# A change to a kernel

A Trainium2 kernel in raw Bass. Each change is traced through the code before it is run; then its result is given, and at the end why.

## The reference

~~~python
import numpy as np
import jax
import jax.numpy as jnp
def _softmax(x, axis=-1):
    return jax.nn.softmax(x, axis=axis)
def _gelu(x):
    return jax.nn.gelu(x, approximate=True)
def _silu(x):
    return jax.nn.silu(x)
def _sigmoid(x):
    return jax.nn.sigmoid(x)
def _layernorm(x, axis=-1, eps=1e-05):
    m = jnp.mean(x, axis=axis, keepdims=True)
    v = jnp.var(x, axis=axis, keepdims=True)
    return (x - m) / jnp.sqrt(v + eps)
def _scatter_add(tgt, idx, src, axis=0):
    return tgt.at[idx].add(src)
def _segment_sum(src, seg, n):
    return jax.ops.segment_sum(src, seg, n)
kernel_name = 'mk_gnn_resnorm_d2_gnn_r16_2f83c0'
def setup_inputs(seed: int=0):
    np.random.seed(seed)
    _w = jnp.asarray
    def _rec_inputs():
        import jax
        import jax.numpy as jnp
        _gk = jax.random.key(seed)
        x = -8.776e-05 + 1 * jax.random.normal(jax.random.fold_in(_gk, 1), (2500, 128), jnp.float32)
        _s = jax.random.randint(jax.random.fold_in(_gk, 2), (40000,), 0, 2500, jnp.int32)
        _d = jax.random.randint(jax.random.fold_in(_gk, 3), (40000,), 0, 2500, jnp.int32)
        _loop = jnp.arange(2500, dtype=jnp.int32)
        src = jnp.concatenate([_s, _d, _loop])
        dst = jnp.concatenate([_d, _s, _loop])
        _o = jnp.argsort(dst, stable=True)
        src = src[_o]
        dst = dst[_o]
        edge_attr_100 = 0.000154925 + 1.00009 * jax.random.normal(jax.random.fold_in(_gk, 12), (82500, 100), jnp.float32)
        edge_weight = jax.random.uniform(jax.random.fold_in(_gk, 14), (82500,), jnp.float32, 0.0, 0.999998)
        return (x, src, dst, edge_attr_100, edge_weight)
    x, src, dst, edge_attr_100, edge_weight = _rec_inputs()
    def _L0_gnn_setup():
        import jax, jax.numpy as jnp
        import numpy as np
        N = 2500
        E = 25000
        H = 128
        F = 128
        G = 100
        L = 6
        CUTOFF = 10.0
        PI = float(np.pi)
        LOG2 = float(np.log(2.0))
        def ssp(x):
            return jax.nn.softplus(x) - LOG2
        key = jax.random.key(seed)
        ks = jax.random.split(key, 14)
        s = 0.05
        return {'z': jax.random.normal(ks[0], (N, H), dtype=jnp.float32), 'edge_index': jax.random.randint(ks[1], (2, E), 0, N), 'edge_length': jax.random.uniform(ks[2], (E,), dtype=jnp.float32), 'edge_attr': jax.random.normal(ks[3], (E, G), dtype=jnp.float32), 'mlp_w1': jax.random.normal(ks[4], (L, G, F), dtype=jnp.float32) * s, 'mlp_b1': jnp.zeros((L, F), dtype=jnp.float32), 'mlp_w2': jax.random.normal(ks[5], (L, F, F), dtype=jnp.float32) * s, 'mlp_b2': jnp.zeros((L, F), dtype=jnp.float32), 'conv_w1': jax.random.normal(ks[6], (L, H, F), dtype=jnp.float32) * s, 'conv_w2': jax.random.normal(ks[7], (L, F, H), dtype=jnp.float32) * s, 'conv_b2': jnp.zeros((L, H), dtype=jnp.float32), 'lin_w': jax.random.normal(ks[8], (L, H, H), dtype=jnp.float32) * s, 'lin_b': jnp.zeros((L, H), dtype=jnp.float32)}
    _L0_gnn_all = _L0_gnn_setup()
    _L0_gnn_in = {k: v for k, v in _L0_gnn_all.items() if k in ('mlp_w1', 'mlp_b1', 'mlp_w2', 'mlp_b2', 'conv_w1', 'conv_w2', 'conv_b2', 'lin_w', 'lin_b')}
    del _L0_gnn_all
    def _L1_gnn_setup():
        import jax, jax.numpy as jnp
        import numpy as np
        N_NODES = 3125
        N_EDGES = 50000
        D = 128
        L = 3
        key = jax.random.key(seed)
        ks = jax.random.split(key, 8)
        h = jax.random.normal(ks[0], (N_NODES, D), dtype=jnp.float32)
        src = jax.random.randint(ks[1], (N_EDGES,), 0, N_NODES, dtype=jnp.int32)
        dst = jax.random.randint(ks[2], (N_EDGES,), 0, N_NODES, dtype=jnp.int32)
        w_scale = 0.05
        W1 = jax.random.normal(ks[3], (L, D, D), dtype=jnp.float32) * w_scale
        b1 = jnp.zeros((L, D), dtype=jnp.float32)
        W2 = jax.random.normal(ks[4], (L, D, D), dtype=jnp.float32) * w_scale
        b2 = jnp.zeros((L, D), dtype=jnp.float32)
        eps = jnp.zeros((L,), dtype=jnp.float32)
        return {'h': h, 'src': src, 'dst': dst, 'W1': W1, 'b1': b1, 'W2': W2, 'b2': b2, 'eps': eps}
    _L1_gnn_all = _L1_gnn_setup()
    _L1_gnn_in = {k: v for k, v in _L1_gnn_all.items() if k in ('W1', 'b1', 'W2', 'b2', 'eps')}
    del _L1_gnn_all
    return {'x': x, 'src': src, 'dst': dst, 'edge_attr_100': edge_attr_100, 'edge_weight': edge_weight, 'L0_gnn_mlp_w1': _L0_gnn_in['mlp_w1'], 'L0_gnn_mlp_b1': _L0_gnn_in['mlp_b1'], 'L0_gnn_mlp_w2': _L0_gnn_in['mlp_w2'], 'L0_gnn_mlp_b2': _L0_gnn_in['mlp_b2'], 'L0_gnn_conv_w1': _L0_gnn_in['conv_w1'], 'L0_gnn_conv_w2': _L0_gnn_in['conv_w2'], 'L0_gnn_conv_b2': _L0_gnn_in['conv_b2'], 'L0_gnn_lin_w': _L0_gnn_in['lin_w'], 'L0_gnn_lin_b': _L0_gnn_in['lin_b'], 'L1_gnn_W1': _L1_gnn_in['W1'], 'L1_gnn_b1': _L1_gnn_in['b1'], 'L1_gnn_W2': _L1_gnn_in['W2'], 'L1_gnn_b2': _L1_gnn_in['b2'], 'L1_gnn_eps': _L1_gnn_in['eps']}
def reference(x, src, dst, edge_attr_100, edge_weight, L0_gnn_mlp_w1, L0_gnn_mlp_b1, L0_gnn_mlp_w2, L0_gnn_mlp_b2, L0_gnn_conv_w1, L0_gnn_conv_w2, L0_gnn_conv_b2, L0_gnn_lin_w, L0_gnn_lin_b, L1_gnn_W1, L1_gnn_b1, L1_gnn_W2, L1_gnn_b2, L1_gnn_eps):
    import jax
    import jax.numpy as jnp
    def _L0_gnn_ref(z, edge_index, edge_length, edge_attr, mlp_w1, mlp_b1, mlp_w2, mlp_b2, conv_w1, conv_w2, conv_b2, lin_w, lin_b):
        import jax, jax.numpy as jnp
        import numpy as np
        N = 2500
        E = 25000
        H = 128
        F = 128
        G = 100
        L = 6
        CUTOFF = 10.0
        PI = float(np.pi)
        LOG2 = float(np.log(2.0))
        def ssp(x):
            return jax.nn.softplus(x) - LOG2
        src = edge_index[0]
        dst = edge_index[1]
        C = 0.5 * (jnp.cos(edge_length * PI / CUTOFF) + 1.0)
        C = C * (edge_length <= CUTOFF) * (edge_length >= 0.0)
        h = z
        for l in range(L):
            W = ssp(edge_attr @ mlp_w1[l] + mlp_b1[l]) @ mlp_w2[l] + mlp_b2[l]
            W = W * C[:, None]
            xf = h @ conv_w1[l]
            msg = xf[src] * W
            agg = jax.ops.segment_sum(msg, dst, num_segments=N)
            x2 = agg @ conv_w2[l] + conv_b2[l]
            h = h + (ssp(x2) @ lin_w[l] + lin_b[l])
        return h
    def _L1_gnn_ref(h, src, dst, W1, b1, W2, b2, eps):
        import jax, jax.numpy as jnp
        import numpy as np
        N_NODES = 3125
        N_EDGES = 50000
        D = 128
        L = 3
        n = h.shape[0]
        for l in range(W1.shape[0]):
            agg = jax.ops.segment_sum(h[src], dst, num_segments=n)
            z = (1.0 + eps[l]) * h + agg
            hid = jnp.maximum(z @ W1[l] + b1[l], 0.0)
            h = hid @ W2[l] + b2[l]
        return h
    edge_index = jnp.stack([src, dst])
    x = _layernorm(x + _L0_gnn_ref(x, edge_index, edge_weight, edge_attr_100, L0_gnn_mlp_w1, L0_gnn_mlp_b1, L0_gnn_mlp_w2, L0_gnn_mlp_b2, L0_gnn_conv_w1, L0_gnn_conv_w2, L0_gnn_conv_b2, L0_gnn_lin_w, L0_gnn_lin_b), axis=-1)
    x = _layernorm(x + _L1_gnn_ref(x, src, dst, L1_gnn_W1, L1_gnn_b1, L1_gnn_W2, L1_gnn_b2, L1_gnn_eps), axis=-1)
    return x
_drawn_inputs = setup_inputs
def setup_inputs(seed=0):
    import zlib
    import numpy as np
    out = dict(_drawn_inputs(seed))
    spreads = {'L0_gnn_mlp_b1': (0.0, 0.1),
     'L0_gnn_mlp_b2': (0.0, 0.1),
     'L0_gnn_conv_b2': (0.0, 0.1),
     'L0_gnn_lin_b': (0.0, 0.1),
     'L1_gnn_b1': (0.0, 0.1),
     'L1_gnn_b2': (0.0, 0.1),
     'L1_gnn_eps': (0.0, 0.1)}
    factors = {}
    for name, (base, spread) in spreads.items():
        noise = np.random.default_rng([zlib.crc32(name.encode()), seed]).standard_normal(out[name].shape)
        drawn = base * np.exp(spread * noise) if base else spread * noise
        out[name] = jnp.asarray(drawn.astype(out[name].dtype))
    for name, factor in factors.items():
        out[name] = (out[name] * factor).astype(out[name].dtype)
    return out
~~~

## The kernel

This version passes the check below. Parts that the changes do not touch are left out, as marked.

~~~python
import concourse.bass as bass
from concourse import mybir
from contextlib import ExitStack
import math
P = 128
N = 2500
E = 82500
F = 128
G = 100
L0 = 6
L1 = 3
TPG = 4
GE = TPG * P
S = 6
U = 18
Q = U // S
NG = -(-E // GE)
NIT = NG // U
assert NG % U == 0 and U % S == 0
EP = NG * GE
LAST_TILES = -(-(E - (NG - 1) * GE) // P)
WIN = 32
KMAX = N // WIN + 1
CH = 512
NCH = -(-N // CH)
# ... lines 26 to 29 left out
HB = 2
BG = NG // (L0 * NIT)
# ... lines 32 to 34 left out
assert S % HB == 0 and U % HB == 0
assert BG * L0 * NIT == NG and BG == Q
COUNT_MAX = 255
# ... lines 38 to 45 stand in the diff
def gnn_program(nc, xT_d, src_d, srcc_d, dst_d, plan_d, ew_d, attr_d, edge_w_d, b2_d, first_w_d, node_w_d, gin_w_d,
                ident_d, iota_d, out_d):
    f32, i32, bf16, i16 = mybir.dt.float32, mybir.dt.int32, mybir.dt.bfloat16, mybir.dt.int16
    ACT, ALU, AX = mybir.ActivationFunctionType, mybir.AluOpType, mybir.AxisListType
    RMAX = bass.bass_isa.ReduceOp.max
    table_d = [nc.dram_tensor(f"node_table{i}", [NP, F], f32, kind="Internal").ap() for i in range(2)]
    with ExitStack() as ctx:
        def sb(name, shape, dt=f32):
            return ctx.enter_context(nc.sbuf_tensor(name, shape, dt))
        def psum(name, n):
            return [ctx.enter_context(nc.psum_tensor(f"{name}{i}", [P, 512], f32)) for i in range(n)]
        def sem(name):
            return ctx.enter_context(nc.semaphore(name))
        def slot_sems(name, n=S):
            return [sem(f"{name}{i}") for i in range(n)]
        hT = sb("hT", [P, NP])
# ... lines 62 to 68 stand in the diff
        eps_col = sb("eps_col", [P, 1])
        plan = sb("plan", [P, NG + NIT])
        early_now = sb("early_now", [P, NIT], i32)
# ... lines 72 to 82 stand in the diff
        eps1 = sb("eps1", [P, 1])
        rel = sb("rel", [P, NG * TPG])
        cut = sb("cut", [P, NG * TPG])
        base_f = sb("base_f", [P, NG])
        base_i = sb("base_i", [P, NG], i32)
# ... lines 88 to 106 left out
        rel_count = sb("rel_count", [P, BT])
        src_count = sb("src_count", [P, BT])
# ... lines 109 to 115 stand in the diff
        stage = rows[:, 0:NCH, :]
        rel_now = sb("rel_now", [P, U * TPG])
        cut_now = sb("cut_now", [P, U * TPG])
        win_now = sb("win_now", [P, WIN])
        xc = sb("xc", [P, 2, GE])
        first_w = xc[:, 1, 0:F]
        ex = sb("ex", [P, 2, GE])
        stage_one, step_one = ex[:, 0, :], ex[:, 1, :]
        lg = sb("lg", [P, 2, GE])
        hid = sb("hid", [P, 3, GE])
        msg = sb("msg", [P, 3, GE])
# ... lines 127 to 129 left out
        ps_h, ps_w, ps_a = (psum(name, 2) for name in ("ps_h", "ps_w", "ps_a"))
# ... lines 131 to 133 left out
        dst_in, first_in, plan_in, consts_in, consts_set = (sem(s) for s in
            ("dst_in", "first_in", "plan_in", "consts_in", "consts_set"))
# ... lines 136 to 149 stand in the diff
        exp_done = slot_sems("exp_")
        slices_set, win_set, count_slices = sem("slices_set"), sem("win_set"), sem("count_slices")
        tile_hot, tile_counted = slot_sems("tile_hot", TPG), slot_sems("tile_counted", TPG)
        count_added = sem("count_added")
        counts_ready = sem("counts_ready")
        hi_done, mid_done, lo_done, agg_sum, agg_in = (sem(s) for s in
            ("hi_done", "mid_done", "lo_done", "agg_sum", "agg_in"))
        proj_done, proj_copied = sem("proj_done"), sem("proj_copied")
        n_prod1, n_clamp, n_exp, n_act, n_ssp, n_prod2 = (sem(s) for s in
            ("n_prod1", "n_clamp", "n_exp", "n_act", "n_ssp", "n_prod2"))
        turned, staged, rest_done = sem("turned"), sem("staged"), sem("rest_done")
        out_prod, out_copied = sem("out_prod"), sem("out_copied")
        half_step = sem("half_step")
        HALF_PROD1, HALF_CLAMP, HALF_EXP, HALF_ACT, HALF_SSP, HALF_PROD2, HALF_H, HALF_PROJ, HALF_COPIED = range(1, 10)
        x_in, h_kept = sem("x_in"), sem("h_kept")
        h_done, agg_clear, z_done = sem("h_done"), sem("agg_clear"), sem("z_done")
        ln_sum, ln_mean, ln_dev, ln_sq, ln_var, ln_newton, ln_log, ln_inv, ln_done, ln_keep = (sem(s) for s in
            ("ln_sum", "ln_mean", "ln_dev", "ln_sq", "ln_var", "ln_newton", "ln_log", "ln_inv", "ln_done", "ln_keep"))
        out_done = sem("out_done")
        gate = sem("gate")
        table_rows = [t.rearrange("(c j p) f -> c p j f", j=CH // P, p=P) for t in table_d]
        def load_passes(eng):
            eng.wait_ge(ready, 1)
            return eng.value_load(passes[0:1, 0:1], min_val=1, max_val=KMAX)
        class Uses:
# ... lines 175 to 181 left out
            def wait(self, sems, u):
                self.eng.wait_ge(sems[u % S], self.value(u))
            def wait_count(self, sem, j):
                self.eng.wait_ge(sem, self.value(j * S))
            def wait_dma(self, sems, u, dmas=1):
                self.eng.wait_ge(sems[u % S], self.value(u, 16 * dmas, 0))
        def wait_rows(eng, done, it, u):
# ... lines 189 to 195 left out
            eng.wait_ge(rows_in[u % S], eng.snap(value + landed))
        def half_steps(layer, step_a, sem_b, before=0):
# ... lines 198 to 203 left out
        def load_early(eng, it, least=0):
            return eng.value_load(early_now[0:1, bass.ds(it, 1)], min_val=least, max_val=NCH - 1)
# ... lines 206 to 215 stand in the diff
            sp.dma_start(dst_i, dst_d).then_inc(dst_in, 16)
            sp.dma_start(first_w, first_w_d).then_inc(first_in, 16)
# ... lines 218 to 221 left out
            def edge_weights(layer):
                sp.dma_start(edge_w[:, :], edge_w_d[bass.ds(layer, 1)].rearrange("a p t -> (a p) t")
                             ).then_inc(edge_w_in, 16)
                sp.dma_start(b2_row[:, :], b2_d[bass.ds(layer, 1)].rearrange("a p t -> (a p) t")
                             ).then_inc(edge_w_in, 16)
# ... lines 227 to 229 left out
            def edge_loads(layer, with_attr):
                with sp.Fori(0, K) as k:
                    with sp.Fori(0, NIT) as it:
                        uses = Uses(sp, layer * (K * NIT) + k * NIT + it)
                        for u in range(U):
                            g = it * U + u
                            uses.wait(msg_done, u - S)
                            sp.dma_start(idx[:, u % S, :], src_d[bass.ds(g, 1)].rearrange("a p t -> (a p) t")
                                         ).then_inc(idx_in[u % S], 16)
                            if with_attr:
                                uses.wait(mm1_done, u - S)
                                sp.dma_start(attr[:, u % S, :], attr_d[bass.ds(g, 1)].rearrange("a p t -> (a p) t")
                                             ).then_inc(attr_in[u % S], 16)
            with sp.Fori(0, L0) as layer:
                edge_loads(layer, True)
                with sp.If(layer < L0 - 1):
                    sp.wait_ge(add_done[(U - 1) % S], (layer + 1) * (K * (NIT * Q)) + 1)
                    edge_weights(layer + 1)
            sp.wait_ge(add_done[(U - 1) % S], L0 * (K * (NIT * Q)) + 1)
# ... lines 249 to 252 left out
            with sp.Fori(0, L1) as g:
# ... lines 254 to 256 left out
                with sp.If(most > COUNT_MAX):
                    edge_loads(L0 + g, False)
        @block.gpsimd
# ... lines 260 to 266 stand in the diff
            pool.memset(scratch[:, CLEAR_DVE:CLEAR_POOL], 0.0).then_inc(pool_cleared, 1)
            pool.wait_ge(pre, 3)
# ... lines 269 to 272 left out
            def gather(layer, tables, half):
                pool.wait_ge(table_in, tables * (16 * NCH))
                pool.sem_inc(gate, 1)
                with pool.Fori(0, K) as k:
                    with pool.Fori(0, NIT) as it:
                        uses = Uses(pool, layer * (K * NIT) + k * NIT + it)
                        for u in range(U):
                            uses.wait_dma(idx_in, u)
                            uses.wait(msg_done, u - S)
# ... lines 282 to 303 left out
        def _(pe):
            for s in mm1_done + mm2_done + agg_done + tile_counted:
                pe.sem_inc(s, 1)
            def project(c, m, copied):
                pe.wait_ge(proj_copied, copied)
                for j in range(CH // P):
                    mm = pe.matmul(ps_t[c % 2][:, j * P:(j + 1) * P], hT[:, c * CH + j * P:c * CH + (j + 1) * P],
                                   m, start=True, stop=True)
                mm.then_inc(proj_done, 1)
            pe.wait_ge(first_in, 32)
# ... lines 314 to 320 stand in the diff
                uses.wait(add_done, u - 2)
                for t in range(TPG):
                    mm = pe.matmul(ps_a[u % 2][:, 0:WIN], source[:, t * F:(t + 1) * F], onehot[:, u // HB % 2, u % HB * TPG + t, :],
                                   start=(t == 0), stop=(t == TPG - 1))
                mm.then_inc(agg_done[u % S], 1)
            def count_tile(uses, q):
                j, t = q // TPG, q % TPG
                uses.wait_count(tile_hot[t], j)
                if t == 0:
                    uses.wait_count(count_added, j - 1)
                for b in range(NB + 1):
                    src_side = src_hot[:, q % 2, b * P:(b + 1) * P] if b < NB else ones_mat[:, :]
                    mm = pe.matmul(ps_c[:, b * WIN:(b + 1) * WIN], src_side, dst_hot[:, j % 2, t, :],
                                   start=(t == 0 and b % (512 // WIN) == 0), stop=(t == TPG - 1),
                                   skip_group_check=True)
                mm.then_inc(tile_counted[t], 1)
            def chunk_prod1(start, done):
                pe.wait_ge(proj_copied, done + (NCH + 1))
                pe.matmul(ps_t[0], node_w[:, NW_CW2:NW_CW2 + F], aggT[:, bass.ds(start, CH)],
                          start=True, stop=True).then_inc(n_prod1, 1)
            def chunk_prod2(done):
                pe.wait_ge(n_ssp, done)
                pe.matmul(ps_t[1], node_w[:, NW_LIN:NW_LIN + F], step_one, start=True, stop=True
                          ).then_inc(n_prod2, 1)
            def chunk_project(done):
                pe.wait_ge(h_done, done)
                for j in range(CH // P):
# ... lines 348 to 375 stand in the diff
                                uses.wait(msg_done, u)
                                aggregate(uses, u, msg[:, u % 3, :])
                            if i == 0:
                                with pe.If(load_early(pe, it) > 0):
                                    early = load_early(pe, it, 1)
                                    pe.wait_ge(node_w_in, layer * 16 + 16)
                                    uses.wait(add_done, -1)
                                    uses.wait_count(count_added, -1)
# ... lines 384 to 392 left out
                with pe.If(load_early(pe, NIT - 1) > 0):
                    pe.wait_ge(node_w_in, layer * 16 + 16)
                    pe.wait_ge(add_done[(U - 1) % S], (layer + 1) * (K * (NIT * Q)) + 1)
# ... lines 396 to 402 left out
                    for (i, half, h, value), signal in zip(half_steps(layer, HALF_H, h_done), (half_step, proj_done)):
                        pe.wait_ge(h, value)
                        pe.wait_ge(proj_copied, layer * NCH + (2 * NCH + 1))
                        for j in range(CH // P // 2):
                            mm = pe.matmul(ps_t[i][:, j * P:(j + 1) * P], step_one[:, half][:, j * P:(j + 1) * P],
# ... lines 408 to 457 left out
            def turn(g, c):
                if c >= 2 or not isinstance(g, int):
                    pe.wait_ge(staged, g * NCH + c - 1)
                for j in range(CH // P):
                    mm = pe.matmul(ps_a[c % 2][:, j * P:(j + 1) * P], hT[:, c * CH + j * P:c * CH + (j + 1) * P],
                                   ident[:, :], start=True, stop=True)
                mm.then_inc(turned, 1)
            def sums(g, c, r, blocks):
                for b in blocks:
# ... lines 467 to 471 left out
                    mm = pe.matmul(ps_t[c % 2][:, 0:nodes_in(c)], parts[r][:, b * P:(b + 1) * P],
# ... lines 473 to 523 left out
            for c in range(NCH):
# ... lines 525 to 527 left out
                for j in range(CH // P):
                    mm = pe.matmul(ps_t[c % 2][:, j * P:(j + 1) * P], hT[:, c * CH + j * P:c * CH + (j + 1) * P],
                                   ident[:, :], start=True, stop=True)
                mm.then_inc(out_prod, 1)
        @block.scalar
# ... lines 533 to 539 stand in the diff
                    act.wait_ge(proj_copied, copies + 2)
                    act.dma_start(table_rows[table][bass.ds(c, 1)].rearrange("c p j f -> (c p) j f"),
                                  rows_of_chunk.rearrange("p (j f) -> p j f", f=F)).then_inc(table_in, 16)
                if isinstance(half, int):
                    to(half)
                else:
                    with act.If(half > 0):
# ... lines 547 to 549 left out
            def project(table, c, half):
                act.wait_ge(proj_done, table * NCH + c + 1)
                act.copy(stage[:, c, :], ps_t[c % 2]).then_inc(proj_copied, 1)
# ... lines 553 to 564 stand in the diff
            K = load_passes(act)
            def chunk_softplus(done):
                act.wait_ge(n_clamp, done)
                act.activation(step_one, step_one, ACT.Exp).then_inc(n_exp, 1)
                act.wait_ge(n_exp, done)
                act.activation(step_one, step_one, ACT.Ln, bias=half_col[:, :], scale=0.5).then_inc(n_act, 1)
            def chunk_store(c, done, half):
                act.wait_ge(proj_done, done + NCH)
                act.wait_ge(table_in, (done + (NCH - 1)) * 16)
                act.copy(stage_one, ps_t[0]).then_inc(proj_copied, 1)
                store(stage_one, c, done + NCH, half)
# ... lines 576 to 585 stand in the diff
                            if u == 3:
# ... lines 587 to 597 stand in the diff
                        act.wait_ge(clamp, value)
                        act.activation(step_one[:, half], step_one[:, half], ACT.Exp).then_inc(exp, 1)
                        act.wait_ge(exp, value + (HALF_EXP - HALF_CLAMP if i == 0 else 0))
                        act.activation(step_one[:, half], step_one[:, half], ACT.Ln, bias=half_col[:, :], scale=0.5
                                       ).then_inc(signal, 1)
                    for (i, half, proj, value), signal in zip(half_steps(layer, HALF_PROJ, proj_done, NCH),
# ... lines 604 to 606 left out
                        act.copy(stage_one[:, half], ps_t[i][:, 0:CH // 2]).then_inc(signal, 1)
                    act.wait_ge(half_step, layer * HALF_COPIED + HALF_COPIED)
                    store(stage_one, NCH - 1, layer * NCH + 2 * NCH, next_half)
                with act.Else():
                    for c in range(NCH + 2):
                        if c < NCH:
                            act.wait_ge(n_clamp, layer * NCH + c + 1)
                            act.activation(xc[:, c % 2, :], xc[:, c % 2, :], ACT.Exp).then_inc(n_exp, 1)
                            act.wait_ge(n_exp, layer * NCH + c + 1)
                            act.activation(lg[:, c % 2, :], xc[:, c % 2, :], ACT.Ln, bias=half_col[:, :], scale=0.5
                                           ).then_inc(n_act, 1)
                        if c >= 2:
                            project(layer + 1, c - 2, next_half)
                act.wait_ge(proj_done, layer * NCH + 2 * NCH)
# ... lines 621 to 628 stand in the diff
                    if c < NCH:
                        act.wait_ge(ln_dev, r * NCH + c + 1)
                        if c >= 2:
                            act.wait_ge(ln_var, r * NCH + c - 1)
                        act.activation(lg[:, c % 2, :], col(hT, c), ACT.Square).then_inc(ln_sq, 1)
                    if 1 <= c <= NCH:
# ... lines 635 to 641 left out
                        act.activation(ex[:, d % 2, :], ex[:, d % 2, :], ACT.Exp, scale=-0.5).then_inc(ln_inv, 1)
                    if c >= 3 and r == 0:
                        act.wait_ge(ln_done, c - 2)
                        act.copy(col(xT, c - 3), col(hT, c - 3)).then_inc(ln_keep, 1)
            layer_norm(0)
            def gin_relu(g, c):
# ... lines 648 to 650 left out
                act.activation(hid[:, c % 2, :], ps_h[c % 2][:, :], ACT.Relu,
                               bias=gin_w[:, GW_B1:GW_B1 + 1]).then_inc(n_act, 1)
            def keep_turned(g, c):
# ... lines 654 to 656 left out
                act.copy(stage[:, c, :], ps_a[c % 2][:, :]).then_inc(staged, 1)
# ... lines 658 to 668 left out
            with act.Else():
                for c in range(NCH - 1):
                    keep_turned(0, c)
                with act.Fori(0, L1) as g:
                    for c in range(NCH + 1):
                        if c == NCH - 1:
                            act.wait_ge(turned, g * NCH + NCH)
                            act.copy(stage[:, c, :], ps_a[c % 2][:, :]).then_inc(staged, 1)
                        if c < NCH:
                            act.wait_ge(agg_sum, g * NCH + 1)
                            act.wait_ge(staged, g * NCH + c + 1)
                            act.copy(col(hi, c), stage[:, c, :]).then_inc(hi_done, 1)
                        if c >= 1:
                            act.wait_ge(rest_done, g * NCH + c)
                            act.copy(col(mid, c - 1), stage[:, c - 1, :]).then_inc(mid_done, 1)
# ... lines 684 to 696 left out
            for c in range(NCH):
                act.wait_ge(out_prod, c + 1)
                act.copy(stage[:, c, :], ps_t[c % 2]).then_inc(out_copied, 1)
                act.wait_ge(out_copied, c + 1)
                full = min((N - c * CH) // P, CH // P)
                act.dma_start(out_d[c * CH:c * CH + full * P, :].rearrange("(j p) f -> p j f", p=P),
                              stage[:, c, 0:full * F].rearrange("p (j f) -> p j f", f=F)).then_inc(out_done, 16)
                rest = min(N - c * CH, CH) - full * P
                if rest:
                    act.dma_start(out_d[c * CH + full * P:N, :], stage[0:rest, c, full * F:(full + 1) * F]
                                  ).then_inc(out_done, 16)
# ... lines 708 to 714 stand in the diff
            dve.memset(aggT[:, :], 0.0).then_inc(agg_clear, 1)
            dve.wait_ge(dst_in, 16)
# ... lines 717 to 721 left out
            dve.tensor_reduce(ends[:, 1, :], grouped, AX.X, ALU.max).then_inc(pre, 1)
            dve.wait_ge(pre, 2)
# ... lines 724 to 737 stand in the diff
            dve.tensor_tensor(span, ends_all[:, 0, :], ends_all[:, 1, :], ALU.add).then_inc(pre, 1)
            dve.wait_ge(pre, 5)
# ... lines 740 to 746 left out
            dve.tensor_scalar(passes[:, :], span_s[:, :], 1.0, None, ALU.add).then_inc(pre, 1)
# ... lines 748 to 754 left out
            dve.tensor_tensor(plan[:, 0:NG], base_f[:, :], plan[:, 0:NG], ALU.subtract).then_inc(pre, 1)
            dve.tensor_scalar(sorted_dst[:, :], span_max[:, :], float(WIN), None, ALU.is_lt).then_inc(pre, 1)
            dve.wait_ge(pre, 14)
            dve.tensor_reduce(slack[:, :], plan[:, 0:NG], AX.X, ALU.min).then_inc(pre, 1)
# ... lines 759 to 764 left out
            dve.tensor_tensor(grouped, grouped, base_f[:, :].unsqueeze(2).broadcast_to([P, NG, TPG]),
                              ALU.subtract).then_inc(pre, 1)
# ... lines 767 to 814 left out
            def add_counts(uses, j, b):
# ... lines 816 to 819 left out
                dve.tensor_tensor(window, window, ps_c.rearrange("p (b w) -> p b w", w=WIN), ALU.add
                                  ).then_inc(count_added, 1)
            def iteration_slices(it, n):
                dve.tensor_copy(rel_now[:, :], rel[:, bass.ds(it * (U * TPG), U * TPG)]).then_inc(slices_set, 1)
                dve.tensor_copy(cut_now[:, :], cut[:, bass.ds(it * (U * TPG), U * TPG)]).then_inc(slices_set, 1)
# ... lines 825 to 829 left out
            def chunk_ssp(done):
                dve.wait_ge(n_act, done)
                dve.scalar_tensor_tensor(out=step_one, in0=ps_t[0], scalar=cb2_ln2[:, :],
                                         in1=step_one, op0=ALU.add, op1=ALU.max).then_inc(n_ssp, 1)
            def chunk_h(start, done):
                dve.wait_ge(n_prod2, done)
                dve.wait_ge(h_kept, done)
# ... lines 837 to 840 left out
            def after_edges(layer):
                with dve.If(layer < L0 - 1):
# ... lines 843 to 848 left out
            with dve.Fori(0, L0) as layer:
                dve.wait_ge(node_w_in, layer * 16 + 16)
# ... lines 851 to 857 stand in the diff
                    with dve.Fori(0, NIT) as it:
                        n = dve.snap(layer * (K * NIT) + k * NIT + it)
# ... lines 860 to 862 left out
                        turn = layer * K + k
                        counted = dve.snap(layer * NIT + it)
# ... lines 865 to 879 stand in the diff
                            if 0 <= u < U:
                                if u % HB == 0:
                                    match(u, equal_done)
                                uses.wait(mm2_done, u)
                                wait_rows(dve, turn, it, u)
                                dve.tensor_tensor(msg[:, u % 3, :], ps_w[u % 2][:, :], rows[:, u % S, :], ALU.mult
                                                  ).then_inc(msg_done[u % S], 1)
# ... lines 887 to 902 left out
                with dve.If(load_early(dve, NIT - 1) > 0):
                    for (i, half, prod1, value), signal in zip(half_steps(layer, HALF_PROD1, n_prod1), (half_step, n_clamp)):
                        dve.wait_ge(prod1, value)
                        dve.tensor_scalar(step_one[:, half], ps_h[i][:, 0:CH // 2], node_w[:, NW_CB2:NW_CB2 + 1],
                                          XCLAMP, ALU.add, ALU.min).then_inc(signal, 1)
# ... lines 908 to 1011 left out
            with dve.Else():
                with dve.Fori(0, L1) as g:
                    for c in range(NCH + 1):
# ... lines 1015 to 1018 left out
                        if c >= 1:
                            dve.wait_ge(mid_done, g * NCH + c)
                            dve.tensor_tensor(col(lo, c - 1), stage[:, c - 1, :],
                                              col(mid, c - 1), ALU.subtract).then_inc(lo_done, 1)
# ... lines 1023 to 1030 left out
def kernel(x, src, dst, edge_attr_100, edge_weight, L0_gnn_mlp_w1, L0_gnn_mlp_b1, L0_gnn_mlp_w2, L0_gnn_mlp_b2,
# ... lines 1032 to 1036 left out
    def arr(a):
        return np.asarray(a)
    def padded(a, n, value=0):
        return np.concatenate([a, np.full((n - a.shape[0],) + a.shape[1:], value, a.dtype)])
    def by_column(a):
        return np.ascontiguousarray(a.reshape(NG * TPG, P).T)
    xT = np.ascontiguousarray(padded(arr(x), NP).T)
    src_g = np.ascontiguousarray(padded(arr(src), EP).reshape(NG, TPG, P).transpose(0, 2, 1))
# ... lines 1045 to 1058 stand in the diff
    b2_row = np.ascontiguousarray(arr(L0_gnn_mlp_b2)[:, None, :])
    b2_row = np.concatenate([b2_row, b2_row[:1]])
    node_w = np.concatenate([arr(L0_gnn_conv_w2), arr(L0_gnn_lin_w), next_w, arr(L0_gnn_conv_b2)[:, :, None],
                             arr(L0_gnn_lin_b)[:, :, None]], axis=2)
    node_w = np.concatenate([node_w, node_w[:1]])
    eps = np.ascontiguousarray(np.broadcast_to(arr(L1_gnn_eps)[:, None, None], (L1, P, 1)))
    gin_w = np.concatenate([arr(L1_gnn_W1), arr(L1_gnn_W2), arr(L1_gnn_b1)[:, :, None],
                            arr(L1_gnn_b2)[:, :, None], eps], axis=2)
    ident = np.eye(P, dtype=np.float32)
# ... lines 1068 to 1078 left out
~~~

## The check

Each version is built for the chip and then run in the instruction-level simulator with its race detector on. The run must end, and the outputs must be finite and agree with the reference within bounds. A version can fail by a data race, a semaphore race, a deadlock, NaN or inf, wrong values, a read of memory that it has not written, or a refusal by the build. The simulator fills memory that was never written with NaN and refuses most reads of bytes that still belong to an earlier tile.

## Change 1, to the kernel above

~~~diff
--- before.py
+++ after.py
@@ -38,8 +38,11 @@
 CUTOFF = 10.0
 LN2 = math.log(2.0)
 XCLAMP = 40.0
+LOG_MAX = 50.0
 LN_EPS = 1e-5
-EW_W1, EW_W2, EW_B1, EW_N = 0, F, 2 * F, 2 * F + 1
+EW_W1, EW_W2, EW_N = 0, F, 2 * F
+ONES_ROW = 96
+G1 = G + 1
 NW_CW2, NW_LIN, NW_NEXT, NW_CB2, NW_LB, NW_N = 0, F, 2 * F, 3 * F, 3 * F + 1, 3 * F + 2
 GW_W1, GW_W2, GW_B1, GW_B2, GW_EPS, GW_N = 0, F, 2 * F, 2 * F + 1, 2 * F + 2, 2 * F + 3
 COUNT_STEP = {4 + q + q // TPG: q for q in range(BT)}
@@ -62,7 +65,8 @@
         aggT = sb("aggT", [P, NP])
         ident = sb("ident", [P, P])
         mean_mat = sb("mean_mat", [P, P])
-        ones3 = sb("ones3", [3, P], bf16)
+        minus_ln2 = sb("minus_ln2", [P, P])
+        ones_row = sb("ones_row", [1, P])
         iota = sb("iota", [P, NP], i16)
         half_col = sb("half_col", [P, 1])
         half_pi = sb("half_pi", [P, 1])
@@ -72,11 +76,8 @@
         slack = sb("slack", [P, 1])
         sorted_dst = sb("sorted_dst", [P, 1])
         edge_w = sb("edge_w", [P, EW_N])
-        b1_ln2 = sb("b1_ln2", [P, 1])
         b2_row = sb("b2_row", [1, F])
-        b2_rest = sb("b2_rest", [1, 2, F])
-        b2_flat = sb("b2_flat", [1, 3, F], bf16)
-        b2_parts = sb("b2_parts", [3, GE], bf16)
+        seed_rows = sb("seed_rows", [P, GE])
         node_w = sb("node_w", [P, NW_N])
         cb2_ln2 = sb("cb2_ln2", [P, 1])
         gin_w = node_w[:, 0:GW_N]
@@ -109,7 +110,7 @@
         most_edges = sb("most_edges", [P, 1])
         most_edges_i = sb("most_edges_i", [P, 1], i32)
         attr_buf = sb("attr_buf", [P, S, GE])
-        attr = attr_buf[0:G]
+        attr = attr_buf[0:G1]
         xT = attr_buf[:, 0:NCH, :].rearrange("p c n -> p (c n)")
         idx = sb("idx", [P, S, TPG], i32)
         rows = sb("rows", [P, S, GE])
@@ -136,14 +137,14 @@
         pre = sem("pre")
         ends_reduced, cosine_done, ready = sem("ends_reduced"), sem("cosine_done"), sem("ready")
         edge_w_in, node_w_in, gin_w_in = sem("edge_w_in"), sem("node_w_in"), sem("gin_w_in")
-        b2_split, b2_in = sem("b2_split"), sem("b2_in")
+        primed, seed_kept, seeded = sem("primed"), sem("seed_kept"), slot_sems("seeded")
         gin_w_free = sem("gin_w_free")
         b1_set, cb2_set, eps1_set = sem("b1_set"), sem("cb2_set"), sem("eps1_set")
         table_in = sem("table_in")
         early_set, act_cleared, pool_cleared, dve_cleared = (sem(s) for s in
             ("early_set", "act_cleared", "pool_cleared", "dve_cleared"))
         attr_in, idx_in, rows_in = slot_sems("attr_in"), slot_sems("idx_in"), slot_sems("rows_in")
-        mm1_done, clamp_done, log_done, ssp_done = (slot_sems(s) for s in ("mm1_", "clamp_", "log_", "ssp_"))
+        mm1_done, log_done, ssp_done = (slot_sems(s) for s in ("mm1_", "log_", "ssp_"))
         mm2_done, msg_done, hot_done, agg_done, add_done = (slot_sems(s) for s in
                                                             ("mm2_", "msg_", "hot_", "agg_", "add_"))
         equal_done = slot_sems("equal_")
@@ -206,10 +207,6 @@
         def load_most_edges(eng):
             eng.wait_ge(counts_ready, 1)
             return eng.value_load(most_edges_i[0:1, 0:1], min_val=0, max_val=COUNT_MAX + 1)
-        def b2_loads(eng, layer):
-            eng.wait_ge(b2_split, layer * 5 + 5)
-            for t in range(TPG):
-                eng.dma_start(b2_parts[:, t * F:(t + 1) * F], b2_flat[0:1, :, :]).then_inc(b2_in, 16)
         block = ctx.enter_context(nc.Block())
         @block.sync
         def _(sp):
@@ -260,7 +257,8 @@
         def _(pool):
             pool.memset(half_pi[:, :], math.pi / 2).then_inc(consts_set, 1)
             pool.memset(half_col[:, :], 0.5).then_inc(consts_set, 1)
-            pool.memset(ones3[:, :], 1.0).then_inc(consts_set, 1)
+            pool.memset(minus_ln2[:, :], -LN2).then_inc(consts_set, 1)
+            pool.memset(ones_row[:, :], 1.0).then_inc(consts_set, 1)
             pool.memset(ones_mat[:, :], 1.0).then_inc(consts_set, 1)
             pool.memset(mean_mat[:, :], 1.0 / F).then_inc(consts_set, 1)
             pool.memset(eps_col[:, :], LN_EPS).then_inc(consts_set, 1)
@@ -314,7 +312,7 @@
             for c in range(NCH):
                 project(c, first_w, c + 1)
             pe.wait_ge(consts_in, 16 * 4)
-            pe.wait_ge(consts_set, 6)
+            pe.wait_ge(consts_set, 7)
             K = load_passes(pe)
             def aggregate(uses, u, source):
                 uses.wait(hot_done, u - u % HB)
@@ -348,28 +346,38 @@
                     mm = pe.matmul(ps_t[0][:, j * P:(j + 1) * P], step_one[:, j * P:(j + 1) * P],
                                    node_w[:, NW_NEXT:NW_NEXT + F], start=True, stop=True)
                 mm.then_inc(proj_done, 1)
+            def prime(layer):
+                pe.wait_ge(edge_w_in, layer * 32 + 32)
+                pe.wait_ge(b1_set, layer + 1)
+                pe.wait_ge(h_kept, layer * NCH + 1)
+                for j in range(2):
+                    for t in range(TPG):
+                        tile = ps_w[j][:, t * F:(t + 1) * F]
+                        pe.matmul(tile, minus_ln2[:, :], edge_w[:, EW_W2:EW_W2 + F], start=(t == 0), stop=False,
+                                  skip_group_check=True)
+                        mm = pe.matmul(tile, ones_row[:, :], b2_row[:, :], start=False, stop=(t == TPG - 1),
+                                       skip_group_check=True)
+                mm.then_inc(primed, 1)
             pe.wait_ge(early_set, 1)
             with pe.Fori(0, L0) as layer:
+                prime(layer)
                 with pe.Fori(0, K) as k:
                     with pe.Fori(0, NIT) as it:
                         uses = Uses(pe, layer * (K * NIT) + k * NIT + it)
                         for i in range(U + 4):
-                            if i == 0:
-                                pe.wait_ge(edge_w_in, layer * 32 + 32)
-                                pe.wait_ge(b2_in, layer * (16 * TPG) + 16 * TPG)
                             if i < U:
                                 uses.wait_dma(attr_in, i)
                                 uses.wait(ssp_done, i - 2)
-                                pe.matmul(ps_h[i % 2][:, :], edge_w[0:G, EW_W1:EW_W1 + F], attr[:, i % S, :],
+                                pe.matmul(ps_h[i % 2][:, :], edge_w[0:G1, EW_W1:EW_W1 + F], attr[:, i % S, :],
                                           start=True, stop=True).then_inc(mm1_done[i % S], 1)
                             u = i - 2
                             if 0 <= u < U:
                                 uses.wait(ssp_done, u)
-                                uses.wait(msg_done, u - 2)
-                                pe.matmul(ps_w[u % 2][:, :], ones3[:, :], b2_parts[:, :], start=True, stop=False)
+                                uses.wait(seeded, u)
                                 for t in range(TPG):
                                     mm = pe.matmul(ps_w[u % 2][:, t * F:(t + 1) * F], hid[:, u % 3, t * P:(t + 1) * P],
-                                                   edge_w[:, EW_W2:EW_W2 + F], start=False, stop=(t == TPG - 1))
+                                                   edge_w[:, EW_W2:EW_W2 + F], start=False, stop=(t == TPG - 1),
+                                                   skip_group_check=True)
                                 mm.then_inc(mm2_done[u % S], 1)
                             u = i - 4
                             if u >= 0:
@@ -533,7 +541,7 @@
         def _(act):
             act.preload_act_table_set("natural_log_exp_and_others")
             act.sem_inc(proj_copied, 2)
-            for s in exp_done + log_done:
+            for s in exp_done + log_done + seeded:
                 act.sem_inc(s, 1)
             def store(rows_of_chunk, c, copies, half):
                 def to(table):
@@ -553,12 +561,11 @@
                 store(stage[:, c, :], c, table * NCH + c + 1, half)
             for c in range(NCH):
                 project(0, c, 0)
-            act.wait_ge(consts_set, 6)
+            act.wait_ge(consts_set, 7)
             act.wait_ge(pre, 10)
             act.activation(cut[:, :], cut[:, :], ACT.Sin, bias=half_pi[:, :], scale=-math.pi / CUTOFF
                            ).then_inc(cosine_done, 1)
             act.preload_act_table_set("natural_log_exp_and_others")
-            b2_loads(act, 0)
             act.wait_ge(agg_clear, 1)
             act.copy(scratch[:, TABLES:TABLES + NP], aggT[:, :]).then_inc(act_cleared, 1)
             act.copy(scratch[:, TABLES + NP:CLEAR_ACT], aggT[:, :]).then_inc(act_cleared, 1)
@@ -576,10 +583,13 @@
             act.wait_ge(early_set, 1)
             with act.Fori(0, L0) as layer:
                 next_half = act.snap((layer + 1) & 1)
+                act.wait_ge(primed, layer + 1)
+                act.copy(seed_rows[:, :], ps_w[0][:, :]).then_inc(seed_kept, 1)
+                act.wait_ge(seed_kept, layer + 1)
                 with act.Fori(0, K) as k:
                     with act.Fori(0, NIT) as it:
                         uses = Uses(act, layer * (K * NIT) + k * NIT + it)
-                        for u in range(U):
+                        for u in range(U + 1):
                             if u == 1:
                                 with act.If(load_early(act, it) > 0):
                                     chunk_softplus(layer * NCH + load_early(act, it, 1))
@@ -587,11 +597,16 @@
                                 with act.If(load_early(act, it) > 0):
                                     early = load_early(act, it, 1)
                                     chunk_store(act.snap(early - 1), layer * NCH + early, next_half)
-                            uses.wait(clamp_done, u)
-                            act.activation(xc[:, u % 2, :], xc[:, u % 2, :], ACT.Exp).then_inc(exp_done[u % S], 1)
-                            uses.wait(exp_done, u)
-                            act.activation(lg[:, u % 2, :], xc[:, u % 2, :], ACT.Ln, bias=half_col[:, :], scale=0.5
-                                           ).then_inc(log_done[u % S], 1)
+                            if u < U:
+                                uses.wait(mm1_done, u)
+                                act.activation(xc[:, u % 2, :], ps_h[u % 2][:, :], ACT.Exp).then_inc(exp_done[u % S], 1)
+                                uses.wait(exp_done, u)
+                                act.activation(lg[:, u % 2, :], xc[:, u % 2, :], ACT.Ln, bias=half_col[:, :]
+                                               ).then_inc(log_done[u % S], 1)
+                            v = u - 1
+                            if v >= 0:
+                                uses.wait(msg_done, v - 2)
+                                act.copy(ps_w[v % 2][:, :], seed_rows[:, :]).then_inc(seeded[v % S], 1)
                 with act.If(load_early(act, NIT - 1) > 0):
                     for (i, half, clamp, value), exp, signal in zip(half_steps(layer, HALF_CLAMP, n_clamp),
                                                                     (half_step, n_exp), (half_step, n_act)):
@@ -621,8 +636,6 @@
                 act.wait_ge(h_kept, layer * NCH + NCH + 1)
                 act.dma_start(node_w[:, :], node_w_d[bass.ds(layer + 1, 1)].rearrange("a p t -> (a p) t")
                               ).then_inc(node_w_in, 16)
-                with act.If(layer < L0 - 1):
-                    b2_loads(act, layer + 1)
             act.wait_ge(table_in, (L0 + 1) * NCH * 16)
             def layer_norm(r):
                 for c in range(NCH + 3):
@@ -708,7 +721,7 @@
             act.wait_ge(out_done, 16 * (NCH + (1 if N % P else 0)))
         @block.vector
         def _(dve):
-            for s in clamp_done + ssp_done + msg_done + equal_done + hot_done + add_done + tile_hot + [count_added]:
+            for s in ssp_done + msg_done + equal_done + hot_done + add_done + tile_hot + [count_added]:
                 dve.sem_inc(s, 1)
             dve.sem_inc(gin_w_free, 1)
             dve.sem_inc(h_kept, 1)
@@ -724,14 +737,8 @@
             dve.tensor_scalar(ends[:, 0, :], base_f[:, :], -1.0, None, ALU.mult).then_inc(pre, 1)
             def prepare_edge_weights(layer):
                 dve.wait_ge(edge_w_in, layer * 32 + 32)
-                dve.tensor_scalar(b1_ln2[:, :], edge_w[:, EW_B1:EW_B1 + 1], -LN2, None, ALU.add).then_inc(b1_set, 1)
-                for r in range(3):
-                    rest = b2_row[:, :] if r == 0 else b2_rest[:, r - 1, :]
-                    dve.tensor_copy(b2_flat[:, r, :], rest).then_inc(b2_split, 1)
-                    if r < 2:
-                        dve.wait_ge(b2_split, layer * 5 + 2 * r + 1)
-                        dve.tensor_tensor(b2_rest[:, r, :], rest, b2_flat[:, r, :], ALU.subtract).then_inc(b2_split, 1)
-                        dve.wait_ge(b2_split, layer * 5 + 2 * r + 2)
+                b1 = edge_w[ONES_ROW:ONES_ROW + 1, EW_W1:EW_W1 + F]
+                dve.tensor_scalar(b1, b1, -LN2, None, ALU.add).then_inc(b1_set, 1)
             dve.memset(scratch[:, CLEAR_ACT:CLEAR_WAITING], 0.0).then_inc(dve_cleared, 1)
             dve.wait_ge(ends_reduced, 1)
             dve.tensor_scalar(base_f[:, :], ends_all[:, 0, :], -1.0, None, ALU.mult).then_inc(pre, 1)
@@ -851,7 +858,6 @@
                 dve.tensor_scalar(cb2_ln2[:, :], node_w[:, NW_CB2:NW_CB2 + 1], -LN2, None, ALU.add
                                   ).then_inc(cb2_set, 1)
                 with dve.Fori(0, K) as k:
-                    dve.wait_ge(b1_set, layer + 1)
                     dve.wait_ge(cb2_set, layer + 1)
                     dve.wait_ge(agg_clear, layer + 1)
                     window_starts(k, layer * K + k)
@@ -865,15 +871,10 @@
                         count_slices_now(counted, n)
                         for i in range(U + 5):
                             if i < U:
-                                uses.wait(mm1_done, i)
-                                dve.tensor_scalar(xc[:, i % 2, :], ps_h[i % 2][:, :], edge_w[:, EW_B1:EW_B1 + 1],
-                                                  XCLAMP, ALU.add, ALU.min).then_inc(clamp_done[i % S], 1)
-                            u = i - 1
-                            if 0 <= u < U:
-                                uses.wait(log_done, u)
-                                dve.scalar_tensor_tensor(out=hid[:, u % 3, :], in0=ps_h[u % 2][:, :],
-                                                         scalar=b1_ln2[:, :], in1=lg[:, u % 2, :],
-                                                         op0=ALU.add, op1=ALU.max).then_inc(ssp_done[u % S], 1)
+                                uses.wait(log_done, i)
+                                dve.scalar_tensor_tensor(out=hid[:, i % 3, :], in0=lg[:, i % 2, :], scalar=LOG_MAX,
+                                                         in1=ps_h[i % 2][:, :], op0=ALU.min, op1=ALU.max
+                                                         ).then_inc(ssp_done[i % S], 1)
                             if i >= 5:
                                 add_window(uses, i - 5, it)
                             u = i - 3
@@ -1045,14 +1046,18 @@
     src_c = by_column(padded(arr(src), EP))
     dst_c = by_column(padded(arr(dst), EP, N))
     ew_c = by_column(padded(arr(edge_weight), EP))
-    attr = np.ascontiguousarray(padded(arr(edge_attr_100), EP).reshape(NG, GE, G).transpose(0, 2, 1))
+    attr = padded(arr(edge_attr_100), EP)
+    attr = np.concatenate([attr[:, :ONES_ROW], np.ones((EP, 1), np.float32), attr[:, ONES_ROW:]], axis=1)
+    attr = np.ascontiguousarray(attr.reshape(NG, GE, G1).transpose(0, 2, 1))
     plan = np.zeros((P, NG + NIT), np.float32)
     for c, it in enumerate(EARLY_AT):
         plan[:, it * U:NG] = (c + 1) * CH
         plan[:, NG + it] = c + 1
     w1 = np.zeros((L0, P, F), np.float32)
-    w1[:, :G] = arr(L0_gnn_mlp_w1)
-    edge_w = np.concatenate([w1, arr(L0_gnn_mlp_w2), arr(L0_gnn_mlp_b1)[:, :, None]], axis=2)
+    w1[:, :ONES_ROW] = arr(L0_gnn_mlp_w1)[:, :ONES_ROW]
+    w1[:, ONES_ROW] = arr(L0_gnn_mlp_b1)
+    w1[:, G1 - (G - ONES_ROW):G1] = arr(L0_gnn_mlp_w1)[:, ONES_ROW:]
+    edge_w = np.concatenate([w1, arr(L0_gnn_mlp_w2)], axis=2)
     first_w = np.ascontiguousarray(arr(L0_gnn_conv_w1)[0])
     next_w = np.roll(arr(L0_gnn_conv_w1), -1, axis=0)
     edge_w = np.concatenate([edge_w, edge_w[:1]])
~~~

### Trace

1. Hunks in order.
 - Constants: `LOG_MAX`, `ONES_ROW = 96`, `G1 = 101`; `EW_B1` goes and `EW_N` becomes 256.
 - SBUF: `minus_ln2`, `ones_row`, `seed_rows` arrive; `ones3`, `b1_ln2`, `b2_rest`, `b2_flat`, `b2_parts` leave. `attr` takes 101 partitions.
 - Semaphores: `primed`, `seed_kept`, `seeded` replace `b2_split`, `b2_in`, `clamp_done`.
 - `b2_loads` leaves; Pool has seven constant memsets, and the PE and ACT waits go from 6 to 7.
 - PE: `prime(layer)`; product 1 over 101 rows; product 2 onto seeded `ps_w`.
 - ACT: keeps `seed_rows`, takes Exp straight from `ps_h`, Ln with bias 0.5 and no scale, and seeds `ps_w` one step late.
 - DVE: b1 shift in place; the clamp is gone; `hid` is written at `i`, not `i-1`.
 - Host: a row of ones in `attr`, b1 as row 96 of `w1`.

2. Space per partition. Removed: 256 + 4 + 1024 + 768 + 1024 + 4 = 3080 bytes. Added: 512 + 512 + 2048 = 3072 bytes. The total does not grow.

3. Host layout. `attr` is columns 0..95, ones, then 96..99, giving 101 rows. `w1[:, 96]` is b1, and `w1[:, 97:101]` takes the remaining four rows of the weight. So product 1 contracts matching rows, and `edge_w[0:G1, ...]` with `attr` gives edge_attr @ w1 plus whatever row 96 holds.

4. What does row 96 hold? `dve.tensor_scalar(b1, b1, -LN2, None, ALU.add).then_inc(b1_set, 1)` turns it into b1 - ln2. One partition starting at 96, SBUF to SBUF, is an ordinary operand. PE reads it only after `pe.wait_ge(b1_set, layer + 1)` in `prime`, ahead of the layer's first product 1. Hence `ps_h` = x - ln2, with x the reference pre-activation.

5. ACT: `act.activation(xc..., ps_h..., ACT.Exp)` gives exp(x - ln2) = 0.5 e^x. Then `ACT.Ln, bias=half_col[:, :]` with scale 1 gives ln(0.5 e^x + 0.5) = softplus(x) - ln2, which is already the reference's `ssp`. At x = 0: exp gives 0.5, Ln(1.0) gives 0, and ssp(0) = 0. DVE takes max(min(lg, 50), x - ln2); at 0 that is max(0, -0.693) = 0. So `hid` equals ssp(x) with its ln2 already taken off. With x near 0.5 in spread, Exp does not overflow.

6. What does the seed add? `prime` runs `pe.matmul(tile, minus_ln2[:, :], edge_w[:, EW_W2:EW_W2 + F], ...)`. The stationary operand is 128 x 128 of -ln2, so every output row holds -ln2 * sum_k W2[k, f]. The K = 1 matmul with `ones_row` adds b2[f]. The seed is b2 - ln2 * colsum(W2).
 Is that term needed? It would be if `hid` were plain softplus. Step 5 shows that `hid` is softplus - ln2, so `hid @ W2` already contains it. The sum in `ps_w` is ssp @ W2 + b2 - ln2 * colsum(W2): ln2 is subtracted twice.

7. Does the seed really arrive? In `prime`, `start=(t == 0)` clears the bank's bits; tiles 1..3 overwrite where bits are clear, and the b2 matmul accumulates. All 512 columns of both banks end with bits set. ACT copies `ps_w[0]` to `seed_rows` after `primed`, then `act.copy(ps_w[v % 2][:, :], seed_rows[:, :])`. The Trainium skill states that an ACT write leaves the bits alone and that a later matmul without the first flag accumulates onto it where the bit is set. Product 2 uses `start=False`, so the seed enters every message in full. No later printed line adds ln2 * colsum(W2) back: `msg` multiplies `ps_w` by `rows` directly.

8. Size. W2 has spread 0.05, so colsum over 128 rows has spread about 0.57, and times 0.693 about 0.39. The true W has spread about 0.14 from ssp (roughly x/2, 0.25, times 0.57), plus 0.1 from b2. The surplus exceeds the true filter. Over about 33 neighbours it shifts `agg` by about 0.39 * 0.57 * 5.7 = 1.3, in all six layers, and a layer norm cannot remove a per-node, per-feature error. Values remain finite.

9. Slots. `ps_h`: PE's product 1 for i waits `ssp_done` of i-2; DVE waited `log_done` before that, so ACT's reads are finished too. `xc` and `lg` at u reuse u-2, and `mm1_done` of u carries the same chain. `ps_w` seed v waits `msg_done` of v-2, and product 2 waits `seeded`. These close.

10. `hid[:, i % 3]` is now written at `i`, before that iteration's `uses.wait(mm2_done, u)` for u = i-3, whose operand shares the slot. Is the overwrite ordered? At i = 3: DVE waits `log_done` 3, behind Exp 3, behind `mm1_done` of 3. PE issued product 2 of 0 in its iteration 2, before product 1 of 3. The Trainium skill states that MATMULs complete in program order, so the chain orders it.

11. Progress, u = 3: ACT does log 3, then seed 2 waits `msg_done` of 0. DVE reaches that at i = 3 after ssp 3, and product 2 of 0 needed seed 0, issued at u = 1. No cycle. The last trip, u = 18, only seeds v = 17, waiting on message 15, which DVE computes at i = 18. The next trip then waits at v = 0 on message 16. Also closed.

12. The early chunk steps are tighter: DVE at i now needs log i, where it needed log i-1, and ACT halts at u = 1 and u = 3 for `n_clamp` and `proj_done`. DVE's placement of those chunk calls is left out, so a cycle there can be neither shown nor excluded.

13. Between layers: `prime` waits `edge_w_in`, whose loads follow the last `add_done`, so the edge loop's reads of `ps_w` are finished. The constants: the old count of 6 with one memset more gives 7.

14. Weighing. The doubled ln2 is certain on every schedule and far above rounding. A hang around the early chunks is possible but rests on unseen lines. The forecast is a run that ends with finite, wrong outputs.

Verdict before the run: it gives wrong values (chance of passing: 4 in 100).

### Result

The version gave wrong values.

~~~text
output 0 (2500, 128): relative error 7.643e-01 (under 2e-2 is asked for); farthest at (2399, 125): -2.111971139907837 for 0.2104119509458542
~~~

## Trying a fix

Steps 5 and 6 found it: ln2 leaves twice, through `bias=half_col` after the b1 shift and through `minus_ln2` in `prime`. Step 8's surplus accounts for relative error 7.643e-01, far above 2e-2, farthest at (2399, 125). The seed must be b2 alone, since `hid` is already ssp.

~~~diff
--- before.py
+++ after.py
@@ -66,5 +66,4 @@
         ident = sb("ident", [P, P])
         mean_mat = sb("mean_mat", [P, P])
-        minus_ln2 = sb("minus_ln2", [P, P])
         ones_row = sb("ones_row", [1, P])
         iota = sb("iota", [P, NP], i16)
@@ -258,5 +257,4 @@
             pool.memset(half_pi[:, :], math.pi / 2).then_inc(consts_set, 1)
             pool.memset(half_col[:, :], 0.5).then_inc(consts_set, 1)
-            pool.memset(minus_ln2[:, :], -LN2).then_inc(consts_set, 1)
             pool.memset(ones_row[:, :], 1.0).then_inc(consts_set, 1)
             pool.memset(ones_mat[:, :], 1.0).then_inc(consts_set, 1)
@@ -313,5 +311,5 @@
                 project(c, first_w, c + 1)
             pe.wait_ge(consts_in, 16 * 4)
-            pe.wait_ge(consts_set, 7)
+            pe.wait_ge(consts_set, 6)
             K = load_passes(pe)
             def aggregate(uses, u, source):
@@ -354,7 +352,5 @@
                     for t in range(TPG):
                         tile = ps_w[j][:, t * F:(t + 1) * F]
-                        pe.matmul(tile, minus_ln2[:, :], edge_w[:, EW_W2:EW_W2 + F], start=(t == 0), stop=False,
-                                  skip_group_check=True)
-                        mm = pe.matmul(tile, ones_row[:, :], b2_row[:, :], start=False, stop=(t == TPG - 1),
+                        mm = pe.matmul(tile, ones_row[:, :], b2_row[:, :], start=(t == 0), stop=(t == TPG - 1),
                                        skip_group_check=True)
                 mm.then_inc(primed, 1)
@@ -562,5 +558,5 @@
             for c in range(NCH):
                 project(0, c, 0)
-            act.wait_ge(consts_set, 7)
+            act.wait_ge(consts_set, 6)
             act.wait_ge(pre, 10)
             act.activation(cut[:, :], cut[:, :], ACT.Sin, bias=half_pi[:, :], scale=-math.pi / CUTOFF
~~~

`ps_w` becomes ssp @ W2 + b2, as in the reference. The b2 product now carries `start=(t == 0)`, so tile 0 clears the bank and tiles 1 to 3 overwrite and set their bits. Six constant memsets match both waits of 6, and 512 bytes per partition are freed. The first run ended without a hang or race, and no wait between engines inside the layers changes. A second numeric fault in left-out lines is the remaining risk. Chance of passing: 91 in 100.

The patched version passed the check.

The pass confirms that the surplus lay in the seed, and the patch cures it; it was not run on a chip. The patch gives up `minus_ln2` and its product; `prime`, `seed_rows`, the early seeding and the missing clamp all stay. The other place to mend is the pair of the b1 shift and the Ln: unshifted b1 with a bias of 1.0 would make `hid` plain softplus, which the old seed fits. The drop of both waits to 6 was not tested alone.

## Why change 1 failed

The reference's algebra decides the case: `ssp` takes log 2 off once, before the product with `mlp_w2`. The kernel before the change computed the same `ssp` and seeded `ps_w` with b2 alone, through `ones3` and `b2_parts`. A chip would compute the same wrong sum, because the Trainium skill says that a matmul without the first flag accumulates where the bit is set, and `prime` sets those bits. Chip: not run.

The trace in hindsight. The forecast was right. Step 6 decided it, using step 5's identity, and step 7 showed that the seed survives into product 2; these hold. The recount agrees with steps 2 and 8: 0.05 · √128 is about 0.57, times 0.693 about 0.39; space is 3080 bytes removed against 3072 added.

Step 12 left a possible hang around the early chunks open, on left-out DVE lines. The failing run reached its output comparison, and the patched version keeps the waits inside the layers and passed, which settles the doubt for the simulator. The slot and progress arguments of steps 9 to 11 are consistent with both runs.

To carry over. When a constant offset is folded into a bias, a log's scale or a seed, write out the whole expression through the last product and count how often the offset is applied; test it at one input, such as x = 0.
